# A change to a kernel

A Trainium2 kernel in Tile for eight cores. Each change is traced through the code before it is run; then its result is given, and at the end why.

## The inputs

From the reference program:

~~~python
kernel_name = 'mk_prb_d2_jaxref_r8_2454fa'
~~~

The reference program's inputs, by name, type and shape, before any split over the cores:

~~~text
L0_attn_x: bfloat16 [2, 1024, 128]
L0_attn_Wq: bfloat16 [128, 1024]
L0_attn_bq: bfloat16 [1024]
L0_attn_Wkv: bfloat16 [128, 256]
L0_attn_bkv: bfloat16 [256]
L0_attn_Wo: bfloat16 [1024, 128]
L0_ffn_router_w: bfloat16 [128, 14]
L0_ffn_w1: bfloat16 [14, 128, 256]
L0_ffn_b1: bfloat16 [14, 256]
L0_ffn_w2: bfloat16 [14, 256, 128]
L0_ffn_b2: bfloat16 [14, 128]
L1_attn_W_in: bfloat16 [128, 512]
L1_attn_W_delta: bfloat16 [256, 256]
L1_attn_b_delta: bfloat16 [256]
L1_attn_W_B: bfloat16 [256, 16]
L1_attn_W_C: bfloat16 [256, 16]
L1_attn_A_log: bfloat16 [256, 16]
L1_attn_D_param: bfloat16 [256]
L1_attn_W_out: bfloat16 [256, 128]
L1_ffn_gate_w: bfloat16 [8, 128]
L1_ffn_w1: bfloat16 [8, 512, 128]
L1_ffn_w2: bfloat16 [8, 128, 512]
~~~

## The kernel

This version passes the check below.

~~~python
import math
from contextlib import ExitStack
import numpy as np
import ml_dtypes
import concourse.bass as bass
from concourse import mybir
F32 = mybir.dt.float32
BF = mybir.dt.bfloat16
ALU = mybir.AluOpType
ACTF = mybir.ActivationFunctionType
AX = mybir.AxisListType
GROUPS = [list(range(8))]
ALL = ("core_a", "core_b", "hbm")
ORDERED = {mybir.EngineType.Activation, mybir.EngineType.DVE, mybir.EngineType.SP}
LNEXP = "natural_log_exp_and_others"
def input_shard_spec():
    return {
        "L0_attn_x": ("core_a", None, None),
        "L1_attn_W_delta": (None, ("core_b", "hbm")),
        "L1_attn_b_delta": (("core_b", "hbm"),),
        "L1_attn_A_log": (("core_b", "hbm"), None),
        "L1_attn_D_param": (("core_b", "hbm"),),
        "L1_ffn_w1": (ALL, None, None),
        "L1_ffn_w2": (ALL, None, None),
    }
def _tables():
    bf = ml_dtypes.bfloat16
    pos = np.arange(1024, dtype=np.float32)[:, None]
    inv = np.exp(-math.log(10000.0) * np.arange(0, 128, 2, dtype=np.float32) / 128)
    ang = pos * inv[None, :]
    pe = np.zeros((1024, 128), np.float32)
    pe[:, 0::2] = np.sin(ang)
    pe[:, 1::2] = np.cos(ang)
    peT = np.ascontiguousarray(pe.T)
    own = np.zeros((4, 128, 288), np.float32)
    for j in range(4):
        own[j, :, 0:256] = peT[:, j::4]
        own[j, :, 256:288] = np.arange(128)[:, None] <= 4 * np.arange(32)[None, :] + j
    mis = np.zeros((128, 248), np.float32)
    mis[:, 0:128] = np.eye(128)
    for d in range(8):
        mis[16 * d:16 * d + 16, 128 + 56 + d] = 1
    return dict(peT=peT.astype(bf), own=own.astype(bf), mis=mis.astype(bf))
def kernel(tc, ins, outs):
    nc = tc.nc
    T = {k: nc.inline_tensor(v, name="tab_" + k) for k, v in _tables().items()}
    V, S, G, PE = nc.vector, nc.scalar, nc.gpsimd, nc.tensor
    sy = nc.sync
    out = outs[0]
    cbd = [nc.dram_tensor(f"cbd{h}", [8 * 128], BF) for h in range(2)]
    ohd = nc.dram_tensor("ohd", [14 * 256], BF)
    with tc.tile_pool(name="w", bufs=1) as wp, tc.tile_pool(name="s", bufs=1) as sp, \
            tc.tile_pool(name="r", bufs=2) as rp, \
            tc.tile_pool(name="ps", bufs=5, space=bass.MemoryType.PSUM) as psp, \
            tc.tile_pool(name="pa", bufs=1, space=bass.MemoryType.PSUM) as pap:
        def ps(shape=(128, 512), dt=F32):
            return psp.tile(list(shape), dt, name="ps", tag="ps")
        main = ExitStack()
        main.enter_context(tc.block(name="main", schedule_with_timeline_sim=True))
        main.enter_context(tc.manual_schedule(engines=ORDERED))
        b_pe = PE.partition_id() // 4
        def table(name):
            tc.keep_in_program_order(S.preload_act_table_set(name))
        table(LNEXP)
        def load(name, shape, src, eng=None):
            t = wp.tile(list(shape), BF, name=name)
            (eng or sy).dma_start(out=t[:], in_=src)
            return t
        x = ins["L0_attn_x"]
        xk = wp.tile([128, 2, 4, 128], BF, name="xk")
        xkv = x[0, :, :].rearrange("(h p g) d -> h p g d", h=2, g=4)
        for h in range(2):
            sy.dma_start(out=xk[:, h, :, :], in_=xkv[h, :, :, :])
        mis = load("mis", (128, 248), T["mis"][:, :], S)
        rw = load("rw", (128, 14), ins["L0_ffn_router_w"][:, :], S)
        wkv = load("wkv", (128, 256), ins["L0_attn_Wkv"][:, :])
        wq = load("wq", (128, 1024), ins["L0_attn_Wq"][:, :])
        j_sy = sy.partition_id() % 4
        own = wp.tile([128, 288], BF, name="own")
        sy.dma_start(out=own[:], in_=T["own"][bass.ds(j_sy, 1), :, :])
        peT = load("peT", (128, 1024), T["peT"][:, :])
        w10 = load("w10", (128, 14, 256), ins["L0_ffn_w1"][:, :, :].rearrange("e d f -> d e f"))
        we1 = load("we1", (128, 4, 128), ins["L1_ffn_w1"][0, :, :].rearrange("(p c) d -> p c d", c=4))
        we2 = load("we2", (128, 512), ins["L1_ffn_w2"][0, :, :])
        bk = load("bk", (128, 1), ins["L0_attn_bkv"][0:128].rearrange("(d o) -> d o", o=1), G)
        bq = load("bq", (128, 8), ins["L0_attn_bq"][:].rearrange("(h d) -> d h", d=128), G)
        b1 = load("b1", (14, 256), ins["L0_ffn_b1"][:, :], G)
        b2 = load("b2", (14, 128), ins["L0_ffn_b2"][:, :], G)
        bv = load("bv", (128, 1), ins["L0_attn_bkv"][128:256].rearrange("(d o) -> d o", o=1), G)
        dpar = wp.tile([128, 1], BF, name="dpar")
        G.memset(dpar[:], 0.0)
        wout = wp.tile([128, 4, 128], BF, name="wout")
        wno = wp.tile([128, 2, 64], BF, name="wno")
        ident = mis[:, 0:128]
        mask = own[:, 256:288]
        eps = wp.tile([128, 1], F32, name="eps")
        V.memset(eps[:], 1e-5)
        nh = wp.tile([128, 1], F32, name="nh")
        V.memset(nh[:], -0.5)
        junk = wp.tile([128, 512], BF, name="junk")
        V.memset(junk[:], 0.0)
        warm = pap.tile([128, 512], F32, name="warm", tag="yp")
        for _ in range(8):
            PE.matmul(warm[:], lhsT=junk[:, 0:128], rhs=junk[:], start=True, stop=True)
        j_v = V.partition_id() % 4
        b_v = V.partition_id() // 4
        vv = sp.tile([128, 8, 132], BF, name="vv")
        V.memset(vv[:, :, 128:129], 1.0)
        identf = wp.tile([128, 128], F32, name="identf")
        G.tensor_copy(out=identf[:], in_=ident)
        rwf = sp.tile([128, 14], F32, name="rwf")
        G.tensor_copy(out=rwf[:], in_=rw[:])
        ohT = sp.tile([128, 256], BF, name="ohT")
        G.memset(ohT[:], 0.0)
        xo = sp.tile([128, 2, 128], BF, name="xo")
        bkf = sp.tile([128, 1], F32, name="bkf")
        G.tensor_copy(out=bkf[:], in_=bk[:])
        bvf = sp.tile([128, 1], F32, name="bvf")
        G.tensor_copy(out=bvf[:], in_=bv[:])
        bqf = sp.tile([128, 8], F32, name="bqf")
        G.tensor_copy(out=bqf[:], in_=bq[:])
        mvk = sp.tile([128, 2, 4, 2], F32, name="mvk")
        rsk = sp.tile([128, 2, 4], F32, name="rsk")
        kept = {}
        def once(name, shape, dt=F32):
            if name not in kept:
                kept[name] = sp.tile(shape, dt, name=name)
            return kept[name]
        def ln_stats(xs, mv, nm):
            n = len(xs)
            st = once("st" + nm, [128, n, 6])
            for k in range(n):
                V.bn_stats(out=st[:, k, :], in_=xs[k])
            for k in range(n):
                V.bn_aggr(out=mv[k], in_=st[:, k, :])
        def rstd_act(h):
            S.activation(out=rsk[:, h, :], in_=mvk[:, h, :, 1], func=ACTF.Ln, bias=eps[:, 0:1])
            S.activation(out=rsk[:, h, :], in_=rsk[:, h, :], func=ACTF.Exp, scale=-0.5)
        def ln_apply(o, xin, mean, rs, eng=V):
            eng.tensor_scalar(out=o, in0=xin, scalar1=mean, scalar2=rs, op0=ALU.subtract, op1=ALU.mult)
        xnk = sp.tile([128, 2, 4, 128], BF, name="xnk")
        xnT = sp.tile([128, 1024], BF, name="xnT")
        kT = sp.tile([128, 1024], BF, name="kT")
        xno = sp.tile([128, 2, 128], F32, name="xno")
        xnoTf = sp.tile([128, 2, 128], F32, name="xnoTf")
        xnoT = sp.tile([128, 256], BF, name="xnoT")
        def ln_norm(h, eng):
            for g in range(4):
                ln_apply(xnk[:, h, g, :], xk[:, h, g, :], mvk[:, h, g, 0:1], rsk[:, h, g:g + 1], eng)
        def ln_T(h):
            tp = ps((128, 4, 128), BF)
            for g in range(4):
                PE.transpose(tp[:, g, :], xnk[:, h, g, :], ident)
            S.copy(out=xnT[:, h * 512:(h + 1) * 512].rearrange("d (p g) -> d g p", g=4), in_=tp[:])
        def k_mm(h, eng):
            p = ps()
            sl = slice(h * 512, (h + 1) * 512)
            PE.matmul(p[:], lhsT=wkv[:, 0:128], rhs=xnT[:, sl], start=True, stop=eng is V)
            if eng is V:
                V.scalar_tensor_tensor(out=kT[:, sl], in0=p[:], scalar=bkf[:, 0:1], in1=peT[:, sl], op0=ALU.add,
                                       op1=ALU.add)
                return
            PE.matmul(p[:], lhsT=ident, rhs=peT[:, sl], start=False, stop=True)
            S.activation(out=kT[:, sl], in_=p[:], func=ACTF.Identity, bias=bkf[:, 0:1])
        def v_mm(h):
            p = ps((128, 4, 128))
            for k in range(4):
                kb = 4 * h + k
                PE.matmul(p[:, k, :], lhsT=xnT[:, kb * 128:(kb + 1) * 128], rhs=wkv[:, 128:256], start=True, stop=True)
            S.copy(out=vv[:, 4 * h:4 * h + 4, 0:128], in_=p[:])
        qT = sp.tile([128, 8, 8, 32], BF, name="qT")
        def q_mm(hh, eng):
            p = ps((128, 2, 256))
            for k in range(2):
                h = hh * 2 + k
                PE.matmul(p[:, k, :], lhsT=wq[:, h * 128:(h + 1) * 128], rhs=xnoT[:], start=True, stop=eng is V)
                if eng is not V:
                    PE.matmul(p[:, k, :], lhsT=ident, rhs=own[:, 0:256], start=False, stop=True)
            for k in range(2):
                h = hh * 2 + k
                o = qT[:, h, :, :].rearrange("p g r -> p (g r)")
                if eng is V:
                    V.scalar_tensor_tensor(out=o, in0=p[:, k, :], scalar=bqf[:, h:h + 1], in1=own[:, 0:256],
                                           op0=ALU.add, op1=ALU.add)
                else:
                    S.activation(out=o, in_=p[:, k, :], func=ACTF.Identity, bias=bqf[:, h:h + 1])
        scale = 1.0 / math.sqrt(128)
        oT = sp.tile([128, 2, 8, 4, 32], BF, name="oT")
        zall = sp.tile([128, 4, 4], F32, name="zall")
        class Chunk:
            def __init__(self, c):
                self.c = c
                self.order = ([0, 1] if c > 1 else []) + [2 * c, 2 * c + 1] + list(range(2 if c > 1 else 0, 2 * c))
                self.left = {0: 0, 2: 0}
                for kb in self.order:
                    for blk in self.blocks(kb):
                        self.left[blk // 2 * 2] += 1
                self.seen = set()
                self.pend = []
                self.todo = list(self.order)
                self.oa = None
            def blocks(self, kb):
                return range(2 if kb == 2 * self.c + 1 else 0, 4)
            def score(self, n=1):
                c = self.c
                for _ in range(n):
                    kb = self.todo.pop(0)
                    off = 256 if kb == 2 * c + 1 else 0
                    p = ps()
                    PE.matmul(p[:, off:], lhsT=kT[:, kb * 128:(kb + 1) * 128],
                              rhs=qT[:, :, 2 * c + off // 256:2 * c + 2, :].rearrange("p h g r -> p g h r"),
                              start=True, stop=True)
                    pt = rp.tile([128, 512], BF, name="pt", tag="pt", bufs=6)
                    S.activation(out=pt[:, off:], in_=p[:, off:], func=ACTF.Exp, scale=scale)
                    if kb >= 2 * c:
                        v = pt[:, off:off + 256].rearrange("p (h r) -> p h r", h=8)
                        G.tensor_tensor(out=v, in0=v, in1=mask.unsqueeze(1).to_broadcast([128, 8, 32]), op=ALU.mult)
                    self.pend.append((kb, pt))
            def pv(self, n=1):
                if self.oa is None:
                    self.oa = pap.tile([128, 4, 256], F32, name="oa", tag="oa")
                for _ in range(n):
                    kb, pt = self.pend.pop(0)
                    for blk in self.blocks(kb):
                        bank = blk // 2 * 2
                        self.left[bank] -= 1
                        PE.matmul(self.oa[:, blk, 0:129], lhsT=pt[:, blk * 128:(blk + 1) * 128], rhs=vv[:, kb, 0:129],
                                  start=bank not in self.seen, stop=self.left[bank] == 0)
                        self.seen.add(bank)
            def norm(self):
                rz = rp.tile([128, 4, 1], F32, name="rz", tag="rz")
                V.reciprocal(out=rz[:], in_=self.oa[:, :, 128:129])
                self.on = rp.tile([128, 4, 128], BF, name="on", tag="on")
                V.tensor_tensor(out=self.on[:], in0=self.oa[:, :, 0:128], in1=rz[:].to_broadcast([128, 4, 128]),
                                op=ALU.mult)
                V.tensor_copy(out=zall[:, self.c, :], in_=self.oa[:, :, 128])
            def flip(self, eng=None):
                c = self.c
                p = ps((128, 4, 128), BF)
                for blk in range(4):
                    PE.transpose(p[:, blk, :], self.on[:, blk, :], ident)
                g0 = 2 * (c % 2)
                o = oT[:, c // 2, :, g0:g0 + 2, :].rearrange("p h g r -> p g h r")
                src = p[:].rearrange("p b (h r) -> p (b h) r", h=4).rearrange("p (g h) r -> p g h r", g=2)
                if eng is V:
                    for g in range(2):
                        V.tensor_scalar(out=o[:, g, :, :], in0=src[:, g, :, :], scalar1=bvf[:, 0:1], scalar2=None,
                                        op0=ALU.add)
                else:
                    S.activation(out=o, in_=src, func=ACTF.Identity, bias=bvf[:, 0:1])
        wr = sp.tile([128, 2], F32, name="wr")
        oh = sp.tile([128, 2, 14], F32, name="oh")
        ex = sp.tile([128, 2, 14], F32, name="ex")
        def route():
            lp = ps((128, 2, 14))
            for h in range(2):
                PE.matmul(lp[:, h, :], lhsT=xnoTf[:, h, :], rhs=rwf[:], start=h == 0, stop=h == 1)
            mx = sp.tile([128, 2, 1], F32, name="mx")
            V.reduce_max(out=mx[:], in_=lp[:], axis=AX.X)
            V.tensor_tensor(out=oh[:], in0=lp[:], in1=mx[:].to_broadcast([128, 2, 14]), op=ALU.is_ge)
            V.tensor_tensor(out=ex[:], in0=lp[:], in1=mx[:].to_broadcast([128, 2, 14]), op=ALU.subtract)
        def route_w():
            sm = sp.tile([128, 2], F32, name="sm")
            for h in range(2):
                S.activation(out=ex[:, h, :], in_=ex[:, h, :], func=ACTF.Exp, accum_out=sm[:, h:h + 1])
            return sm
        def route_T():
            op = ps((14, 2, 128))
            for h in range(2):
                PE.transpose(op[:, h, :], oh[:, h, :], identf[:])
            V.tensor_copy(out=ohT[0:14, :], in_=op[:].rearrange("p a b -> p (a b)"))
        msk = [sp.tile([128, 7, 256], BF, name=f"msk{k}") for k in range(2)]
        xm = [sp.tile([128, 7, 256], BF, name=f"xm{k}") for k in range(2)]
        def load_msk(k):
            sy.dma_start(out=msk[k][:].rearrange("p e t -> p (e t)"),
                         in_=ohd[1792 * k:1792 * k + 1792].rearrange("(o f) -> o f", o=1).to_broadcast([128, 1792]))
        hid = []
        def masks_pe(e, n):
            p = ps((128, 2, 256))
            for k in range(n):
                PE.matmul(p[:, k, :], lhsT=mis[:, e + k:e + k + 1].to_broadcast([128, 128]), rhs=ohT[:], start=True,
                          stop=True)
            V.tensor_tensor(out=xm[0][:, e:e + n, :], in0=p[:, 0:n, :],
                            in1=xnoT[:].unsqueeze(1).to_broadcast([128, n, 256]), op=ALU.mult)
        def masks(k):
            V.tensor_tensor(out=xm[k][:], in0=msk[k][:], in1=xnoT[:].unsqueeze(1).to_broadcast([128, 7, 256]),
                            op=ALU.mult)
        def ffn0_in(e):
            if not hid:
                hid.append(pap.tile([128, 2, 256], F32, name="hid", tag="yp"))
            for c in range(2):
                PE.matmul(hid[0][:, c, :], lhsT=w10[:, e, c::2], rhs=xm[e // 7][:, e % 7, :], start=(e + c == 0),
                          stop=False)
            if e == 13:
                for c in range(2):
                    PE.matmul(hid[0][:, c, :], lhsT=b1[:, c::2], rhs=ohT[0:14, :], start=False, stop=c == 1)
        gm = [[sp.tile([128, 14, 128], BF, name=f"gm{c}{h}") for h in range(2)] for c in range(2)]
        gt = sp.tile([128, 2, 256], BF, name="gt")
        def ffn0_act():
            S.activation(out=gt[:], in_=hid[0][:], func=ACTF.Gelu)
        def ffn0_mask(c, h, ks=(0, 1)):
            sl = slice(h * 128, (h + 1) * 128)
            for k in ks:
                V.tensor_tensor(out=gm[c][h][:, 7 * k:7 * k + 7, :], in0=msk[k][:, :, sl],
                                in1=gt[:, c, sl].unsqueeze(1).to_broadcast([128, 7, 128]), op=ALU.mult)
        x1 = sp.tile([128, 2, 128], F32, name="x1")
        xn1Tf = sp.tile([128, 2, 128], F32, name="xn1Tf")
        xw = [128, 129]
        xn1T = [sp.tile([128, xw[h]], BF, name=f"xn1T{h}") for h in range(2)]
        xall = [sp.tile([128, 8, xw[h]], BF, name=f"xall{h}") for h in range(2)]
        xas = {}
        sms = {}
        def x1_moe(h, c):
            if c == 0:
                xas[h] = ps((128, 128))
            p = xas[h]
            for e in range(14):
                PE.matmul(p[:], lhsT=gm[c][h][:, e, :], rhs=w20[:, e, c, :], start=(e == 0 and c == 0), stop=False)
            if c == 1:
                PE.matmul(p[:], lhsT=ohT[0:14, h * 128:(h + 1) * 128], rhs=b2[:], start=False, stop=True)
        def x1_wo(h):
            pw = ps((128, 128))
            for k in range(8):
                PE.matmul(pw[:], lhsT=oT[:, h, k, :, :].rearrange("p g r -> p (g r)"), rhs=wo[:, k, :],
                          start=(k == 0), stop=(k == 7))
            xa = rp.tile([128, 128], F32, name="xa", tag="xa")
            sms[h] = (xa, pw)
        def x1_sum(h):
            xa, pw = sms[h]
            V.tensor_tensor(out=xa[:], in0=pw[:], in1=xo[:, h, :], op=ALU.add)
            V.scalar_tensor_tensor(out=x1[:, h, :], in0=xas[h][:], scalar=wr[:, h:h + 1], in1=xa[:],
                                   op0=ALU.mult, op1=ALU.add)
        def x1_norm(h, between=None):
            mv = once(f"mvx{h}", [128, 2])
            ln_stats([x1[:, h, :]], [mv[:]], f"x{h}")
            rs = once(f"rsx{h}", [128, 1])
            if h == 0:
                V.tensor_scalar(out=rs[:], in0=mv[:, 1:2], scalar1=1e-5, scalar2=None, op0=ALU.add)
                G.tensor_tensor(out=rs[:], in0=rs[:], in1=nh[:], op=ALU.pow)
            else:
                S.activation(out=rs[:], in_=mv[:, 1:2], func=ACTF.Ln, bias=eps[:, 0:1])
                S.activation(out=rs[:], in_=rs[:], func=ACTF.Exp, scale=-0.5)
            if between:
                between()
            xn = rp.tile([128, 128], F32, name="xn1", tag="xn1")
            ln_apply(xn[:], x1[:, h, :], mv[:, 0:1], rs[:, 0:1])
            xas[h] = xn
        def x1_send(h):
            tp = ps((128, 128))
            PE.transpose(tp[:], xas[h][:], identf[:])
            if h == 0:
                V.tensor_copy(out=xn1T[h][:, 0:128], in_=tp[:])
            else:
                S.copy(out=xn1T[h][:, 0:128], in_=tp[:])
            with tc.collective(replica_groups=GROUPS, shared_outs=[xall[h][:]], sems=1) as cc:
                (recv,) = cc.sems
                cc.remote_dma_broadcast_einops(xall[h][:], xn1T[h][:], remote_sem=recv, repeat="R p f -> S p R f")
                cc.wait_inc(recv, 16, acquire=[xall[h][:]])
            S.copy(out=xn1Tf[:, h, :], in_=tp[:])
        cnt = sp.tile([128, 1], F32, name="cnt")
        zin = sp.tile([128, 16], F32, name="zin")
        ones = sp.tile([128, 1], BF, name="ones")
        G.memset(ones[:], 1.0)
        flag = sp.tile([1, 1], mybir.dt.int32, name="flag")
        def guard_count():
            z = zall[:].rearrange("p a b -> p (a b)")
            G.tensor_scalar(out=zin[:], in0=z, scalar1=1e-30, scalar2=None, op0=ALU.is_gt)
            V.scalar_tensor_tensor(out=zin[:], in0=z, scalar=1e30, in1=zin[:], op0=ALU.is_lt, op1=ALU.mult,
                                   accum_out=cnt[:])
            S.copy(out=xn1T[1][:, 128:129], in_=cnt[:])
        def guard_sum():
            p = ps((1, 8))
            PE.matmul(p[:], lhsT=ones[:], rhs=xall[1][:, :, 128], start=True, stop=True)
            bad = sp.tile([1, 8], F32, name="bad")
            tot = sp.tile([1, 1], F32, name="tot")
            S.activation(out=bad[:], in_=p[:], func=ACTF.Copy, scale=-1.0, bias=2048.0, accum_out=tot[:])
            S.copy(out=flag[:], in_=tot[:])
        def attention_by_max():
            mrow = rp.tile([128, 128], F32, name="xa", tag="xa")
            mbig = rp.tile([128, 128], F32, name="xn1", tag="xn1")
            mk = rp.tile([128, 4, 32], BF, name="mk", tag="mk")
            V.tensor_copy(out=mk[:], in_=mask.unsqueeze(1).to_broadcast([128, 4, 32]))
            mp = ps((128, 128), BF)
            PE.transpose(mp[:], mk[:].rearrange("p h r -> p (h r)"), ident)
            V.tensor_copy(out=mrow[:], in_=mp[:])
            V.tensor_scalar(out=mbig[:], in0=mrow[:], scalar1=1.0, scalar2=3e38, op0=ALU.subtract, op1=ALU.mult)
            for blk in range(8):
                nk = (blk + 1) * 128
                parts = [(lo, min(512, nk - lo)) for lo in range(0, nk, 512)]
                for hq in range(2):
                    qb = rp.tile([128, 4, 32], BF, name="mk", tag="mk")
                    V.tensor_copy(out=qb[:], in_=qT[:, 4 * hq:4 * hq + 4, blk, :])
                    m2 = rp.tile([128, 2], F32, name="m2", tag="m2")
                    sc = []
                    for k, (lo, n) in enumerate(parts):
                        p = ps()
                        PE.matmul(p[:, 0:n], lhsT=qb[:].rearrange("p h r -> p (h r)"), rhs=kT[:, lo:lo + n], start=True,
                                  stop=True)
                        t = rp.tile([128, 512], F32, name="th", tag="th", bufs=2)
                        V.tensor_copy(out=t[:, 0:n], in_=p[:, 0:n])
                        if lo + n == nk:
                            V.tensor_tensor(out=t[:, n - 128:n], in0=t[:, n - 128:n], in1=mrow[:], op=ALU.mult)
                            V.tensor_tensor(out=t[:, n - 128:n], in0=t[:, n - 128:n], in1=mbig[:], op=ALU.add)
                        V.reduce_max(out=m2[:, k:k + 1], in_=t[:, 0:n], axis=AX.X)
                        sc.append(t)
                    m = m2[:, 0:1]
                    if len(parts) == 2:
                        V.tensor_tensor(out=m, in0=m, in1=m2[:, 1:2], op=ALU.max)
                    o = ps((128, 132))
                    for k, (lo, n) in enumerate(parts):
                        V.tensor_scalar(out=sc[k][:, 0:n], in0=sc[k][:, 0:n], scalar1=m, scalar2=None, op0=ALU.subtract)
                        e = rp.tile([128, 512], BF, name="pt", tag="pt", bufs=6)
                        S.activation(out=e[:, 0:n], in_=sc[k][:, 0:n], func=ACTF.Exp, scale=scale)
                        ep = ps((128, 4, 128), BF)
                        for i in range(n // 128):
                            PE.transpose(ep[:, i, :], e[:, i * 128:(i + 1) * 128], ident)
                        et = rp.tile([128, 512], BF, name="pt", tag="pt", bufs=6)
                        V.tensor_copy(out=et[:, 0:n], in_=ep[:, 0:n // 128, :].rearrange("p a b -> p (a b)"))
                        for i in range(n // 128):
                            PE.matmul(o[:, 0:129], lhsT=et[:, i * 128:(i + 1) * 128], rhs=vv[:, lo // 128 + i, 0:129],
                                      start=(lo + i == 0), stop=(lo + (i + 1) * 128 == nk))
                    rz = rp.tile([128, 1], F32, name="sm1", tag="sm1")
                    V.reciprocal(out=rz[:], in_=o[:, 128:129])
                    w = rp.tile([128, 128], BF, name="mk", tag="mk")
                    V.tensor_scalar(out=w[:], in0=o[:, 0:128], scalar1=rz[:, 0:1], scalar2=None, op0=ALU.mult)
                    wp_ = ps((128, 128), BF)
                    PE.transpose(wp_[:], w[:], ident)
                    S.activation(out=oT[:, blk // 4, 4 * hq:4 * hq + 4, blk % 4, :],
                                 in_=wp_[:].rearrange("p (h r) -> p h r", h=4), func=ACTF.Identity, bias=bvf[:, 0:1])
        def again():
            for d in (st, m1, hts, xas, sms, gst):
                d.clear()
            attention_by_max()
            for h in range(2):
                x1_moe(h, 0)
                x1_moe(h, 1)
                x1_wo(h)
                x1_sum(h)
                x1_norm(h)
                x1_send(h)
                gate_a(h)
                gate_b(h)
                gate_c(h)
                gate_d(h)
                moe_in(h)
                moe_xc(h)
                for e in range(8):
                    moe_l1(h, e)
                    moe_l2(h, e)
                moe_out(h)
            for h in range(2):
                pre_u(h)
                pre_delta(h)
                pre_bc(h)
                pre_du(h)
                pre_d(h)
                for i in range(8):
                    spread(h, i)
                    tile_a(h, i)
                    tile_b(h, i)
                    tile_scan(h, i)
                    tile_y(h, i)
                mamba_out(h)
                final(h)
        wall = sp.tile([128, 8, 1024], BF, name="wall")
        def send_experts():
            wtp = ps((128, 8, 128), BF)
            for c in range(4):
                PE.transpose(wtp[:, c, :], we1[:, c, :], ident)
            for c in range(4):
                PE.transpose(wtp[:, 4 + c, :], we2[:, c::4], ident)
            wt = sp.tile([128, 1024], BF, name="wt")
            wtpf = wtp[:].rearrange("p a b -> p (a b)")
            V.tensor_copy(out=wt[:], in_=wtpf)
            with tc.collective(replica_groups=GROUPS, shared_outs=[wall[:]], sems=1, stream="w") as cc:
                (recv,) = cc.sems
                cc.remote_dma_broadcast_einops(wall[:], wt[:], remote_sem=recv, repeat="R p f -> S p R f")
                cc.wait_inc(recv, 16, acquire=[wall[:]])
        nA = sp.tile([128, 8], F32, name="nA")
        winh = sp.tile([128, 256], BF, name="winh")
        wnoh = sp.tile([128, 2, 64], BF, name="wnoh")
        wbr = sp.tile([128, 2, 8, 16], BF, name="wbr")
        wcr = sp.tile([128, 2, 8, 16], BF, name="wcr")
        dD = sp.tile([128, 64], BF, name="dD")
        sel = sp.tile([64, 64, 16], BF, name="sel")
        self_ = sel[:].rearrange("p d n -> p (d n)")
        def ssm_consts():
            S.activation(out=nA[:], in_=alog[:], func=ACTF.Exp)
            G.tensor_scalar(out=winh[:], in0=win[:], scalar1=0.5, scalar2=None, op0=ALU.mult)
            G.tensor_scalar(out=wnoh[:], in0=wno[:], scalar1=0.5, scalar2=None, op0=ALU.mult)
            G.tensor_copy(out=wbr[:], in_=wb[:].unsqueeze(2).to_broadcast([128, 2, 8, 16]))
            G.tensor_copy(out=wcr[:], in_=wc[:].unsqueeze(2).to_broadcast([128, 2, 8, 16]))
            G.tensor_tensor(out=dD[:], in0=mis[:, 0:64], in1=dpar[:, 0:1].to_broadcast([128, 64]), op=ALU.mult)
            G.tensor_scalar(out=nA[:], in0=nA[:], scalar1=-1.0, scalar2=None, op0=ALU.mult)
        G.tensor_copy(out=sel[:], in_=mis[0:64, 0:64].unsqueeze(2).to_broadcast([64, 64, 16]))
        st = {}
        def pre_u(h):
            rhs = xall[h][:, :, 0:128].rearrange("p (b j) q -> p b q j", b=2)[:, bass.ds(b_pe, 1), :, :].rearrange(
                "p o q j -> p (o q) j")
            uT = rp.tile([128, 2, 512], BF, name="uT", tag="uT")
            uo = rp.tile([128, 512], BF, name="uo", tag="uo")
            if h == 1:
                table("silu_and_others")
            for c in range(3):
                p = ps()
                w = winh if h == 0 else win
                wn = wnoh if h == 0 else wno
                lw = w[:, c * 128:(c + 1) * 128] if c < 2 else wn[:].rearrange("p a b -> p (a b)")
                o = uT[:, c, :] if c < 2 else uo[:]
                PE.matmul(p[:], lhsT=lw, rhs=rhs, start=True, stop=True)
                if h == 1:
                    S.activation(out=o, in_=p[:], func=ACTF.Silu)
                else:
                    th = rp.tile([128, 512], F32, name="th", tag="th", bufs=2)
                    S.activation(out=th[:], in_=p[:], func=ACTF.Tanh)
                    V.scalar_tensor_tensor(out=o, in0=th[:], scalar=1.0, in1=p[:], op0=ALU.add, op1=ALU.mult)
            table(LNEXP)
            st[h] = dict(uo=uo, uT=uT, hs={})
        def pre_delta(h):
            s = st[h]
            pd = ps()
            for c in range(2):
                PE.matmul(pd[0:64, :], lhsT=wdl[:, c, :], rhs=s["uT"][:, c, :], start=(c == 0), stop=(c == 1))
            e = rp.tile([64, 512], F32, name="spe", tag="spe")
            V.tensor_scalar(out=e[:], in0=pd[0:64, :], scalar1=bdl[:, 0:1], scalar2=40.0, op0=ALU.add, op1=ALU.min)
            S.activation(out=e[:], in_=e[:], func=ACTF.Exp)
            S.activation(out=e[:], in_=e[:], func=ACTF.Ln, bias=1.0)
            s["e"], s["pd"] = e, pd
        def pre_bc(h):
            s = st[h]
            bc = rp.tile([128, 2, 512], BF, name="bc", tag="bc")
            for q, w in enumerate((wbr, wcr)):
                p = ps()
                for c in range(2):
                    PE.matmul(p[:], lhsT=w[:, c, :, :].rearrange("p a b -> p (a b)"), rhs=s["uT"][:, c, :],
                              start=(c == 0), stop=(c == 1))
                if h == 0:
                    V.tensor_copy(out=bc[:, q, :], in_=p[:])
                else:
                    S.copy(out=bc[:, q, :], in_=p[:])
            s["bc"] = bc
        def pre_du(h):
            s = st[h]
            dd = rp.tile([64, 2, 512], BF, name="dd", tag="dd")
            V.scalar_tensor_tensor(out=dd[:, 0, :], in0=s["pd"][0:64, :], scalar=bdl[:, 0:1], in1=s["e"][:], op0=ALU.add,
                                   op1=ALU.max)
            V.tensor_tensor(out=dd[:, 1, :], in0=dd[:, 0, :], in1=s["uo"][0:64, :], op=ALU.mult)
            s.update(dd=dd, dr={})
        def spread(h, i):
            s = st[h]
            if i < 2:
                for k in range(2):
                    p = ps()
                    PE.matmul(p[:], lhsT=self_[:, i * 128:(i + 1) * 128], rhs=s["dd"][:, k, :], start=True, stop=True)
                    if k == 0:
                        a = rp.tile([128, 512], F32, name="a", tag="a", bufs=4)
                        S.activation(out=a[:], in_=p[:], func=ACTF.Exp, scale=nA[:, i:i + 1])
                        s[i] = a
                    else:
                        s["dr"][i] = p
            else:
                dr = rp.tile([128, 2, 512], BF, name="dr", tag="drt", bufs=8)
                s["dr"][i] = dr
                sy.dma_start(out=dr[:], in_=s["dd"][8 * i:8 * i + 8, :, :].rearrange("d k t -> d (k t)").unsqueeze(
                    1).to_broadcast([8, 16, 1024]))
        def pre_d(h):
            yp = pap.tile([128, 512], F32, name="yp", tag="yp")
            PE.matmul(yp[64:128, :], lhsT=dD[:], rhs=st[h]["uo"][:], start=True, stop=False)
            st[h]["yp"] = yp
        def tile_a(h, i):
            s = st[h]
            if i not in s:
                a = rp.tile([128, 512], F32, name="a", tag="a", bufs=4)
                S.activation(out=a[:], in_=s["dr"][i][:, 0, :], func=ACTF.Exp, scale=nA[:, i:i + 1])
                s[i] = a
        def tile_b(h, i):
            s = st[h]
            bb = rp.tile([128, 512], BF, name="bb", tag="bb", bufs=4)
            if i < 2:
                V.tensor_tensor(out=bb[:], in0=s["dr"][i][:], in1=s["bc"][:, 0, :], op=ALU.mult)
            else:
                G.tensor_tensor(out=bb[:], in0=s["dr"][i][:, 1, :], in1=s["bc"][:, 0, :], op=ALU.mult)
            s[i] = (s[i], bb)
        def tile_scan(h, i, mid=None):
            s = st[h]
            a, bb = s[i]
            hs = rp.tile([128, 512], BF, name="hs", tag="hs", bufs=9)
            V.tensor_tensor_scan(out=hs[:], data0=a[:], data1=bb[:],
                                 initial=0.0 if h == 0 else st[0]["hs"][i][:, 511:512], op0=ALU.mult, op1=ALU.add)
            s["hs"][i] = hs
            if mid:
                mid()
            hc = rp.tile([128, 512], BF, name="hc", tag="hc", bufs=3)
            V.tensor_tensor(out=hc[:], in0=hs[:], in1=s["bc"][:, 1, :], op=ALU.mult)
            s[i] = hc
        def tile_y(h, i, keep=0):
            if keep:
                w = ps()
                for _ in range(keep):
                    PE.matmul(w[:], lhsT=ident, rhs=st[h][i][:], start=True, stop=True)
            PE.matmul(st[h]["yp"][64:128, :], lhsT=mis[:, 128 + 56 - 8 * i:128 + 120 - 8 * i], rhs=st[h][i][:],
                      start=False, stop=(i == 7))
        ys = [sp.tile([128, 8, 128], BF, name=f"ys{h}") for h in range(2)]
        yr = [sp.tile([128, 8, 128], BF, name=f"yr{h}") for h in range(2)]
        for h in range(2):
            G.memset(ys[h][64:128, :, :], 0.0)
        def mamba_out(h):
            s = st[h]
            V.tensor_tensor(out=ys[h][64:128, :, :].rearrange("p (b j) q -> p b q j", b=2)[:, bass.ds(b_v, 1), :, :].rearrange(
                "p o q j -> p (o q) j"),
                            in0=s["yp"][64:128, :].rearrange("p (q j) -> p q j", j=4),
                            in1=s["uo"][64:128, :].rearrange("p (q j) -> p q j", j=4), op=ALU.mult)
            with tc.collective(replica_groups=GROUPS, shared_outs=[yr[h][64:128, :, :]], sems=1) as cc:
                (recv,) = cc.sems
                inc = cc.remote_dma_broadcast_einops(yr[h][64:128, :, :], ys[h][64:128, :, :], remote_sem=recv,
                                                     rearrange="R P S F -> S P R F")
                cc.wait_inc(recv, inc, acquire=[yr[h][64:128, :, :]])
        cbT = [sp.tile([8, 128], BF, name=f"cbT{h}") for h in range(2)]
        cbr = [sp.tile([128, 8, 128], BF, name=f"cbr{h}") for h in range(2)]
        gwf = sp.tile([128, 8], F32, name="gwf")
        gst = {}
        def gate_w():
            gp = ps((128, 8), BF)
            PE.transpose(gp[:], gw[:], mis[0:8, 0:8])
            S.copy(out=gwf[:], in_=gp[:])
        def gate_a(h):
            lp = ps((128, 8))
            PE.matmul(lp[:], lhsT=xn1Tf[:, h, :], rhs=gwf[:], start=True, stop=True)
            lg = rp.tile([128, 8], F32, name="lg", tag="lg")
            S.copy(out=lg[:], in_=lp[:])
            gst[h] = lg
        def gate_ops(h):
            lg = gst[h]
            t8 = rp.tile([128, 8], F32, name="t8", tag="t8")
            ge = rp.tile([128, 8], F32, name="ge", tag="ge")
            sm = rp.tile([128, 1], F32, name="sm1", tag="sm1")
            V.max(out=t8[:], in_=lg[:])
            yield
            V.tensor_scalar(out=ge[:], in0=lg[:], scalar1=t8[:, 1:2], scalar2=None, op0=ALU.is_ge)
            yield
            V.tensor_scalar(out=lg[:], in0=lg[:], scalar1=t8[:, 0:1], scalar2=None, op0=ALU.subtract)
            S.activation(out=lg[:], in_=lg[:], func=ACTF.Exp)
            yield
            V.tensor_tensor(out=ge[:], in0=ge[:], in1=lg[:], op=ALU.mult)
            yield
            V.reduce_sum(out=sm[:], in_=ge[:], axis=AX.X)
            yield
            V.reciprocal(out=sm[:], in_=sm[:])
            yield
            V.tensor_scalar(out=ge[:], in0=ge[:], scalar1=sm[:, 0:1], scalar2=None, op0=ALU.mult)
            gst[h] = (ge, lg)
            yield
        def gate_b(h):
            gst[h, "ops"] = gate_ops(h)
            for _ in range(3):
                next(gst[h, "ops"])
        def gate_c(h):
            for _ in gst[h, "ops"]:
                pass
        def gate_d(h):
            op = ps((8, 128))
            PE.transpose(op[:], gst[h][0][:], identf[:])
            S.copy(out=cbT[h][:], in_=op[:])
        xc = [sp.tile([128, 8, 128], BF, name=f"xc{h}") for h in range(2)]
        def moe_in(h):
            eng = G if h == 0 else sy
            eng.dma_start(out=cbd[h][:].rearrange("(e t) -> e t", e=8), in_=cbT[h][:])
            eng.dma_start(out=cbr[h][:].rearrange("p e t -> p (e t)"),
                         in_=cbd[h][:].rearrange("(o f) -> o f", o=1).to_broadcast([128, 1024]))
        def moe_xc(h):
            V.tensor_tensor(out=xc[h][:], in0=cbr[h][:], in1=xn1T[h][:, 0:128].unsqueeze(1).to_broadcast([128, 8, 128]),
                            op=ALU.mult)
        m1 = {}
        hts = {}
        def moe_l1(h, e):
            p = ps((128, 4, 128))
            for c in range(4):
                PE.matmul(p[:, c, :], lhsT=wall[:, e, c * 128:(c + 1) * 128], rhs=xc[h][:, e, :], start=True, stop=True)
            ht = rp.tile([128, 4, 128], BF, name="ht", tag="ht", bufs=3)
            S.activation(out=ht[:], in_=p[:], func=ACTF.Relu)
            hts[h, e] = ht
        def moe_l2(h, e):
            if not m1:
                m1[0] = pap.tile([128, 2, 512], F32, name="m1", tag="oa")
            for c in range(4):
                PE.matmul(m1[0][:, h, 0:128], lhsT=hts[h, e][:, c, :], rhs=wall[:, e, 512 + c * 128:512 + (c + 1) * 128],
                          start=(e == 0 and c == 0), stop=(e == 7 and c == 3))
        base = sp.tile([128, 2, 128], F32, name="base")
        on = sp.tile([128, 2, 128], BF, name="own_out")
        oall = [sp.tile([128, 8, 128], BF, name=f"oall{h}") for h in range(2)]
        def moe_out(h):
            V.tensor_tensor(out=base[:, h, :], in0=m1[0][:, h, 0:128], in1=x1[:, h, :], op=ALU.add)
        ov = out[:, :, :].rearrange("b (h q j) d -> h q b j d", h=2, j=4)
        def final(h):
            p = ps((128, 128))
            for r in range(8):
                PE.matmul(p[:], lhsT=yr[h][64:128, r, :], rhs=wout[64:128, r % 4, :], start=(r == 0), stop=(r == 7))
            V.tensor_tensor(out=on[:, h, :], in0=p[:], in1=base[:, h, :], op=ALU.add)
            with tc.collective(replica_groups=GROUPS, shared_outs=[oall[h][:]], sems=1, stream="w") as cc:
                (recv,) = cc.sems
                cc.remote_dma_broadcast_einops(oall[h][:], on[:, h, :], remote_sem=recv, repeat="R p f -> S p R f")
                cc.wait_inc(recv, 16, acquire=[oall[h][:]])
            for b in range(2):
                (S if b * h else sy).dma_start(out=ov[h, :, b, :, :], in_=oall[h][:, 4 * b:4 * b + 4, :])
        def fill(n):
            w = pap.tile([128, 512], F32, name="warm", tag="yp")
            for _ in range(n):
                PE.matmul(w[:], lhsT=junk[:, 0:128], rhs=junk[:], start=True, stop=True)
        mvo = sp.tile([128, 2, 2], F32, name="mvo")
        rso = sp.tile([128, 2], F32, name="rso")
        for h in range(2):
            ln_stats([xk[:, h, g, :] for g in range(4)], [mvk[:, h, g, :] for g in range(4)], f"k{h}")
            rstd_act(h)
        V.tensor_copy(out=mvo[:], in_=mvk[:, :, bass.ds(j_v, 1), :].rearrange("p h o s -> p h (o s)"))
        ln_norm(0, V)
        ln_T(0)
        V.tensor_copy(out=rso[:], in_=rsk[:, :, bass.ds(j_v, 1)].rearrange("p h o -> p (h o)"))
        tpos = []
        for k in range(2):
            ln_apply(xno[:, k, :], xk[:, k, bass.ds(j_v, 1), :].rearrange("p o d -> p (o d)"), mvo[:, k, 0:1],
                     rso[:, k:k + 1])
            tpo = ps((128, 128))
            PE.transpose(tpo[:], xno[:, k, :], identf[:])
            tpos.append(tpo)
        for k in range(2):
            V.tensor_copy(out=xnoTf[:, k, :], in_=tpos[k][:])
        for k in range(2):
            S.copy(out=xnoT[:, k * 128:(k + 1) * 128], in_=tpos[k][:])
        ln_norm(1, G)
        route()
        V.tensor_copy(out=xo[:], in_=xk[:, :, bass.ds(j_v, 1), :].rearrange("p h o d -> p h (o d)"))
        k_mm(0, S)
        route_T()
        sy.dma_start(out=ohd[:].rearrange("(e t) -> e t", e=14), in_=ohT[0:14, :])
        sy.dma_start(out=dpar[0:64, :], in_=ins["L1_attn_D_param"][:].rearrange("(d o) -> d o", o=1))
        win = load("win", (128, 256), ins["L1_attn_W_in"][:, 0:256])
        for k in range(2):
            sy.dma_start(out=wno[:, k, :], in_=ins["L1_attn_W_in"][:, bass.ds(j_sy * 64 + 256 * k, 64)])
        load_msk(1)
        load_msk(0)
        wo = load("wo", (128, 8, 128), ins["L0_attn_Wo"][:, :].rearrange("(h d) e -> d h e", d=128))
        w20 = load("w20", (128, 14, 2, 128), ins["L0_ffn_w2"][:, :, :].rearrange("e (p c) d -> p e c d", c=2))
        wdl = load("wdl", (128, 2, 64), ins["L1_attn_W_delta"][:, :].rearrange("(c k) m -> k c m", c=2))
        bdl = load("bdl", (64, 1), ins["L1_attn_b_delta"][:].rearrange("(d o) -> d o", o=1))
        wb = load("wb", (128, 2, 16), ins["L1_attn_W_B"][:, :].rearrange("(c k) m -> k c m", c=2))
        wc = load("wc", (128, 2, 16), ins["L1_attn_W_C"][:, :].rearrange("(c k) m -> k c m", c=2))
        alog = load("alog", (128, 8), ins["L1_attn_A_log"][:, :].rearrange("(i d) n -> (d n) i", i=8))
        sy.dma_start(out=wout[64:128, :, :], in_=ins["L1_attn_W_out"][:, :].rearrange("(j k) m -> k j m", j=4))
        gw = load("gw", (8, 128), ins["L1_ffn_gate_w"][:, :])
        c0, c1, c2, c3 = Chunk(0), Chunk(1), Chunk(2), Chunk(3)
        sm = route_w()
        q_mm(0, S)
        masks_pe(0, 2)
        masks_pe(2, 2)
        q_mm(1, V)
        masks_pe(4, 2)
        ffn0_in(0)
        ffn0_in(1)
        q_mm(2, S)
        masks_pe(6, 1)
        ffn0_in(2)
        ffn0_in(3)
        q_mm(3, V)
        v_mm(0)
        ffn0_in(4)
        ffn0_in(5)
        c0.score(2)
        ffn0_in(6)
        c1.score(2)
        V.reciprocal(out=wr[:], in_=sm[:])
        masks(1)
        send_experts()
        for e in range(7, 9):
            ffn0_in(e)
        ln_T(1)
        c1.score(2)
        table("gelu_and_others")
        c0.pv(2)
        c0.norm()
        for e in range(9, 11):
            ffn0_in(e)
        k_mm(1, V)
        for e in range(11, 14):
            ffn0_in(e)
        ffn0_act()
        table("exp_and_others")
        c1.pv(4)
        v_mm(1)
        c0.flip()
        c2.score(2)
        ffn0_mask(0, 0)
        c1.norm()
        x1_moe(0, 0)
        ffn0_mask(1, 0)
        c1.flip()
        c2.score(1)
        x1_wo(0)
        x1_moe(0, 1)
        x1_sum(0)
        c2.score(1)
        c2.pv(2)
        x1_norm(0)
        ffn0_mask(0, 1, (0,))
        c2.score(2)
        c2.pv(2)
        x1_send(0)
        ssm_consts()
        gate_w()
        gate_a(0)
        ffn0_mask(0, 1, (1,))
        c2.pv(2)
        c3.score(2)
        c2.norm()
        ffn0_mask(1, 1)
        c3.score(1)
        c2.flip(V)
        gate_b(0)
        c3.score(1)
        c3.pv(2)
        pre_u(0)
        c3.score(2)
        c3.pv(2)
        pre_delta(0)
        pre_bc(0)
        c3.score(1)
        c3.pv(2)
        c3.score(1)
        gate_c(0)
        gate_d(0)
        x1_moe(1, 0)
        c3.pv(2)
        pre_du(0)
        c3.norm()
        for i in range(8):
            spread(0, i)
        moe_in(0)
        c3.flip()
        x1_moe(1, 1)
        x1_wo(1)
        tile_b(0, 0)
        tile_scan(0, 0)
        tile_b(0, 1)
        tile_a(0, 2)
        tile_b(0, 2)
        x1_sum(1)
        tile_a(0, 3)
        tile_b(0, 3)
        pre_d(0)
        guard_count()
        x1_norm(1, lambda: tile_scan(0, 1))
        x1_send(1)
        tile_y(0, 0, 2)
        tile_a(0, 4)
        tile_b(0, 4)
        tile_scan(0, 2)
        tile_y(0, 1, 2)
        tile_a(0, 5)
        tile_b(0, 5)
        gate_a(1)
        tile_a(0, 6)
        tile_b(0, 6)
        g1 = gate_ops(1)
        tile_scan(0, 3, lambda: next(g1))
        tile_y(0, 2, 2)
        pre_u(1)
        moe_xc(0)
        tile_scan(0, 4, lambda: next(g1))
        tile_y(0, 3, 2)
        moe_l1(0, 0)
        tile_scan(0, 5)
        pre_delta(1)
        tile_y(0, 4, 2)
        tile_a(0, 7)
        tile_b(0, 7)
        pre_bc(1)
        pre_du(1)
        spread(1, 0)
        spread(1, 1)
        tile_scan(0, 6, lambda: next(g1))
        moe_l2(0, 0)
        for i in range(2, 8):
            spread(1, i)
        tile_y(0, 5, 2)
        tile_scan(0, 7, lambda: next(g1))
        tile_y(0, 6)
        moe_l1(0, 1)
        tile_a(1, 0)
        tile_b(1, 0)
        tile_a(1, 1)
        tile_b(1, 1)
        next(g1)
        tile_scan(1, 0, lambda: next(g1))
        next(g1)
        gate_d(1)
        moe_in(1)
        moe_l1(0, 2)
        moe_l2(0, 1)
        tile_y(0, 7)
        mamba_out(0)
        pre_d(1)
        moe_l1(0, 3)
        moe_l2(0, 2)
        steps = [(0, 4), (0, 5), (0, 6), (0, 7)] + [(1, e) for e in range(8)]
        l2 = [(0, 3)]
        def moe_step():
            if steps:
                moe_l1(*steps[0])
                l2.append(steps.pop(0))
            if len(l2) > 1 or (l2 and not steps):
                moe_l2(*l2.pop(0))
        for i in range(1, 8):
            tile_a(1, i + 1) if i < 7 else None
            tile_b(1, i + 1) if i < 7 else None
            moe_step()
            tile_scan(1, i)
            tile_y(1, i - 1)
            if i == 2:
                moe_xc(1)
            moe_step()
            if i == 5:
                moe_out(0)
                final(0)
        while l2:
            moe_step()
        moe_out(1)
        tile_y(1, 7)
        mamba_out(1)
        guard_sum()
        final(1)
        main.close()
        fv = nc.values_load(flag[0:1, 0:1], min_val=0, max_val=16384)
        with tc.If(fv > 0):
            again()
~~~

## The check

Each version is built for the chip and then run in the instruction-level simulator with its race detector on. The run must end, and the outputs must be finite and agree with the reference within bounds. A version can fail by a data race, a semaphore race, a deadlock, NaN or inf, wrong values, a read of memory that it has not written, or a refusal by the build. The simulator fills memory that was never written with NaN and refuses most reads of bytes that still belong to an earlier tile. Tile gives a tile its slot at its first write; tiles of one tag take their slots in the order in which the code first writes them, while other ready work may be reordered; a deadlock over slots is found when the kernel is built.

## Change 1, to the kernel above

~~~diff
--- before.py
+++ after.py
@@ -888,6 +888,8 @@
         tile_b(1, 0)
         tile_a(1, 1)
         tile_b(1, 1)
+        tile_a(1, 2)
+        tile_b(1, 2)
         next(g1)
         tile_scan(1, 0, lambda: next(g1))
         next(g1)
@@ -909,15 +911,16 @@
             if len(l2) > 1 or (l2 and not steps):
                 moe_l2(*l2.pop(0))
         for i in range(1, 8):
-            tile_a(1, i + 1) if i < 7 else None
-            tile_b(1, i + 1) if i < 7 else None
+            if i < 6:
+                tile_a(1, i + 2)
+                tile_b(1, i + 2)
             moe_step()
             tile_scan(1, i)
             tile_y(1, i - 1)
-            if i == 2:
+            if i == 3:
                 moe_xc(1)
             moe_step()
-            if i == 5:
+            if i == 6:
                 moe_out(0)
                 final(0)
         while l2:
~~~

### Trace

1. Hunks, in order.
 - Hunk 1: `tile_a(1, 2)` and `tile_b(1, 2)` now stand before `tile_scan(1, 0, ...)`. They touch tags `a` (4 slots), `bb` (4 slots), and the `drt` tile of spread(1, 2).
 - Hunk 2a: the loop prefetches tile i+2 instead of i+1, under `if i < 6`.
 - Hunk 2b: `moe_xc(1)` moves from i == 2 to i == 3. It touches `xc[1]`, `cbr[1]`, `xn1T[1]`.
 - Hunk 2c: `moe_out(0)` and `final(0)` move from i == 5 to i == 6. They touch `m1`, `base`, `on`, `oall[0]` and one `ps` slot.

2. Index coverage. Is each tile of h = 1 made exactly once? Tiles 0 and 1 are made as before, and tile 2 in hunk 1. Trip i=1 makes 3, i=2 makes 4, and i=5 makes 7. At i=6 the call would be `tile_a(1, 8)`, and at i=7 tile 9. The printed guard is `i < 6`, so i=5 is the last trip that makes a tile. Every scan i finds its tuple `(a, bb)`; covered.

3. Tag `a`. First writes run (0,0)..(0,7), then (1,0) and (1,1) from `spread`, then (1,2) as number 11. With four slots it waits for number 7, a(0,6), last read by `tile_scan(0, 6)`, which is written earlier on VectorE. At i=1, a(1,3) takes the slot of a(0,7), read by `tile_scan(0, 7)`, also earlier. At i=2, a(1,4) takes that of a(1,0), read by `tile_scan(1, 0)`, already written. At i=5, a(1,7) needs a(1,3), read by the scan at i=3. No wait points forward, so no slot cycle arises.

4. Tag `bb` has the same count: bb(1,2) replaces bb(0,6), and bb(1,7) replaces bb(1,3), each consumed by an earlier scan. The operands of `tile_b(1, 2)` are `s["dr"][2][:, 1, :]` and `s["bc"][:, 0, :]`. The first is filled by the DMA in `spread(1, 2)`, the second by `pre_bc(1)`, and both precede. All are SBUF, so GpSimd is legal there. `tile_a(1, 2)` reads half 0 of the same `drt` tile on ScalarE; `nA` comes from `ssm_consts`.

5. `moe_step` by hand. The list is `steps = [(0, 4), (0, 5), (0, 6), (0, 7)] + [(1, e) for e in range(8)]`, with `l2 = [(0, 3)]` and two calls per trip.
 - i=1: l1(0,4), l2(0,3); then l1(0,5), l2(0,4).
 - i=2: l1(0,6), l2(0,5); then l1(0,7), l2(0,6).
 - i=3, first call: l1(1,0), l2(0,7). Second call: l1(1,1), l2(1,0).
 - i=6, second call: l1(1,7), l2(1,6).
 - i=7: l2(1,7), then nothing.

6. Does `moe_xc(1)` still precede the first reader of `xc[1]`? The reader is `moe_l1(1, 0)`: `PE.matmul(p[:, c, :], lhsT=wall[...], rhs=xc[h][:, e, :], ...)`. In the old loop `moe_xc(1)` stood between the two calls of i=2, before l1(1,0). In the new trip i=3 the order of lines is `moe_step()`, `tile_scan(1, 3)`, `tile_y(1, 2)`, then `if i == 3: moe_xc(1)`. The first call has already issued l1(1,0).

7. Could another line have written `xc[1]` earlier? The tile is made by `xc = [sp.tile([128, 8, 128], BF, name=f"xc{h}") ...]`, with no memset. The only writer is the `V.tensor_tensor(out=xc[h][:], ...)` in `moe_xc`. `moe_xc(0)` writes `xc[0]`, another tile. `again()` comes after `main.close()`. Could the scheduler move the write ahead? Dependencies follow program order, so the later write is ordered behind the read as write-after-read; no edge makes the matmul wait for data. Thus four matmuls of l1(1,0) read 128 columns of `xc[1]` that no instruction has written, and the tile has not even received its slot, since that comes at the first write.

8. Later consumers: l1(1,1), in the second call of i=3, follows `moe_xc(1)` and is sound. So the fault is confined to expert 0 of half 1, but it is met on every schedule.

9. `moe_out(0)` at i=6: it reads `m1[0][:, 0, 0:128]`, completed by l2(0,7) at i=3. `final(0)` reads `yr[0]` after its collective, and `final(1)` remains later, so stream "w" keeps its order. This closes.

10. Weighing. The deeper prefetch fits its slots and indices. The moved `moe_xc(1)` is one `moe_step` too late, so the PE reads `xc[1][:, 0, :]` unwritten. Left to run, NaN fill would spread to the output, but the unwritten read is met first. The forecast is a refused read of never-written memory.

Verdict before the run: it reads memory that it has not written, or goes out of bounds (chance of passing: 3 in 100).

### Result

The version read memory that it had not written, or went out of bounds.

~~~text
concourse.bass_interp.WorkerFailure: Worker process crashed during simulation: 1 (exit code 1), 2 (exit code 1), 3 (exit code 1), 4 (exit code 1), 5 (exit code 1), 6 (exit code 1), 7 (exit code 1), 8 (exit code 1)
Worker 1 raised RuntimeError: Attempt to read data for sbuf tensor xc1_241 (id: 86) accessed memory that's uninitialized
(The other workers' errors are in this exception's `raised`, and on stderr.)
~~~

## Trying a fix

Step 7 of the trace, with step 6, already found this fault: the message's `xc1_241` is `xc[1]`, which `moe_l1(1, 0)` reads at i=3 before `moe_xc(1)` writes it. A repair must put that write before the first `moe_step()` of i=3; the old place, i=2, does so.

~~~diff
--- before.py
+++ after.py
@@ -918,5 +918,5 @@
             tile_scan(1, i)
             tile_y(1, i - 1)
-            if i == 3:
+            if i == 2:
                 moe_xc(1)
             moe_step()
~~~

With `moe_xc(1)` between the two calls of i=2, its write precedes l1(1,0), the first reader of `xc[1]`. The deeper prefetch stays: tags `a` and `bb` each reuse a slot whose scan is already written, and tile 7 is made at i=5. `moe_out(0)` at i=6 follows l2(0,7), and `final(0)` still precedes `final(1)`. The remaining risk is a slot or collective ordering hidden by the first fault, which appears small. Chance of passing: 90 in 100.

The patched version passed the check.

The run confirms that the unwritten read is gone, but the patched version was not run on a chip. The patch cures the fault: the product is again written ahead of its matmul. It gives up one part of the change, the later place of `moe_xc(1)`, and keeps the deeper prefetch and the `i == 6` placement, neither of which was run alone. By program order the head of trip 3, before its first `moe_step()`, would also serve.

## Why change 1 failed

Tile takes dependencies from program order, so a tile must be written, in that order, before it is read. Before the change, `moe_xc(1)` stood between the two calls of trip 2, which put it ahead of its first reader. A chip would be harmed too (not run): expert 0 of half 1 would multiply whatever bytes SBUF held.

The trace in hindsight. Step 6 decided it, using the step 5 recount, and step 7 closed the escape. The slot counts of steps 3 and 4 recount correctly. The patched version keeps the deeper prefetch and the `i == 6` placement of `moe_out(0)` and `final(0)`, so its pass in the check settles those doubts for the simulator, for the two together. The trace named no second fault.

To carry over. When a producer call is moved to another trip of a loop that also drains a work list, recount which call of which trip issues the first consumer, and check that the producer stands before that call in program order.
